# A change to a kernel

A Trainium2 kernel in raw Bass. Each change is traced through the code before it is run; then its result is given, and at the end why.

## The inputs

From the reference program:

~~~python
kernel_name = 'mk_conv_seq_d2_conv_nchw256_7ca1c2'
~~~

The reference program's inputs, by name, type and shape:

~~~text
x: float32 [4, 256, 64, 64]
L0_conv_w1: float32 [16, 256]
L0_conv_b1: float32 [16]
L1_conv_weights: float32 [256, 256, 3, 3]
L1_conv_gamma: float32 [256]
L1_conv_beta: float32 [256]
~~~

## The kernel

This version passes the check below. Parts that the changes do not touch are left out, as marked.

~~~python
from contextlib import ExitStack
import numpy as np
import concourse.bass as bass
from concourse import mybir
F32 = mybir.dt.float32
F32R = mybir.dt.float32r
BF16 = mybir.dt.bfloat16
I16 = mybir.dt.int16
ALU = mybir.AluOpType
ACT = mybir.ActivationFunctionType
AX = mybir.AxisListType
ds = bass.ds
NB, C, H, W = 4, 256, 64, 64
N = H * W
CT = C // 128
KF = 16
SPLIT_A = (1, 1, 2, 2, 1, 3)
SPLIT_B = (1, 2, 1, 2, 3, 1)
KE = KF * len(SPLIT_A)
KS = KE + 3
MT = N // 128
QC = 256
QT = QC // 128
CH = N // QC
GM = 4
G = MT // GM
RP = 4
SC = 512
SCN = QT * N // SC
SL = N // 512
XQ = 4
PROJECT_AT = (2, 4)
WC = 4
DEN = 10.0
EPS = 1e-5
TAPS = 9
PW = W + 2
UR = 16
UN = H // UR
UP = UR // 2
VK = 4
VLEN = VK * CT * UP * PW
PADLEN = CT * (UR + 2) * PW
def items_of(parts):
    out = []
    for g in range(G):
        if "scan" in parts:
            out += [(g, 0, "scan", 0), (g, 0, "scan", 1)]
        if g == 0:
# ... lines 50 to 79 left out
def v_view(t):
    return t[:, 0:VLEN].rearrange("p (k c r w) -> p k c r w", k=VK, c=CT, w=PW)
def pad_view(t):
    return t[:, 0:PADLEN // 2].bitcast(BF16).rearrange("p (c r w) -> p c r w", c=CT, w=PW)
def load_x2(sp, x2d, b, to, sems):
    view = x2d.rearrange("(t p n) -> t p n", p=128, n=CT * QC)
    per = CH // UN
    for k in range(UN):
        for c in range(CT):
            t0 = 1 + b * CH + k * per
            sp.dma_start(to[:, c, k * UR * W:(k + 1) * UR * W].rearrange("p (j n) -> p j n", n=QC),
                         view[t0:t0 + per, :, c * QC:(c + 1) * QC].rearrange("j p n -> p j n")
                         ).then_inc(sems[k], 16)
def sign_unit(nc, act, b, u, r, r_in, due, pads, signed):
    lo, hi = max(u * UR - 1, 0), min((u + 1) * UR + 1, H)
    for k in range(lo // UR, (hi - 1) // UR + 1):
        act.wait_ge(r_in[k], due)
    row = lo - (u * UR - 1)
    for c in range(CT):
        nc.scalar.activation(pads[u % 2][:, c, row:row + hi - lo, 1:1 + W],
                             r[:, c, lo * W:hi * W].rearrange("p (h w) -> p h w", w=W),
                             ACT.Sign).then_inc(signed, 1)
def transform_unit(nc, pad, v, v_done):
    d = [pad[:, :, k:k + 2 * UP - 1:2, :] for k in range(4)]
    nc.gpsimd.tensor_tensor(v[:, 0], d[0], d[2], ALU.subtract)
    nc.gpsimd.tensor_tensor(v[:, 1], d[1], d[2], ALU.add)
    nc.gpsimd.tensor_tensor(v[:, 2], d[2], d[1], ALU.subtract)
    nc.gpsimd.tensor_tensor(v[:, 3], d[1], d[3], ALU.subtract).then_inc(v_done, 1)
def attention(nc, x, w1r, cols, ident, wn, wt, x2d, shared):
    xn, An, Bn, fw, tab, wk, al, sems = shared
    w_in, w_signed, wk_done, al_done, r0_in, pad_zero, signed, v_done = sems
    Fp, f1, f2 = fw[:, 0:512], fw[:, 512:768].bitcast(BF16), fw[:, 768:1024].bitcast(BF16)
    ta, tb = tab[:, 0:512], tab[:, 512:1024]
    pads = [pad_view(fw), pad_view(tab)]
    V = [v_view(An), v_view(Bn)]
    sw = [xn[:, c, TAPS * C:TAPS * C * 3 // 2].bitcast(BF16).rearrange("p (t o) -> p t o", o=C) for c in range(CT)]
    with ExitStack() as ctx:
        def sb(name, shape, dt):
            return ctx.enter_context(nc.sbuf_tensor(name, shape, dt))
        def ps(name, shape, dt=F32):
            return ctx.enter_context(nc.psum_tensor(name, shape, dt))
        def sem(name):
            return ctx.enter_context(nc.semaphore(name))
        xh = sb("xh", [128, MT, C + 2], F32R)
        xl = sb("xl", [128, MT, C], F32R)
        A = sb("A", [128, N], BF16)
        Bq = sb("Bq", [128, N], BF16)
        P = sb("P", [128, 2, GM * QC], F32)
        Ph = sb("Ph", [128, RP, GM, QC], F32R)
        Pl = sb("Pl", [128, RP, GM, QC], F32R)
        w1s = sb("w1s", [128, CT, 128], F32)
        col = sb("col", [128, 8], F32)
        idf = sb("idf", [128, 128], F32)
        idb = sb("idb", [128, 128], BF16)
        pm = sb("pm", [128, SCN], F32)
        negm = sb("negm", [128, QT], F32)
        ms = sb("ms", [128, 3 * QT], BF16)
        mr = sb("mr", [128, 2, QT], F32)
        mrow = sb("mrow", [3 * QT, 128], BF16)
        rd = sb("rd", [128, QT], F32)
        xs = sb("xs", [128, QT, C], F32)
        x2t = sb("x2t", [128, QT, C], F32)
        x2s = sb("x2s", [128, CT, QC], F32)
        pe2 = [ps(f"pe2_{k}", [128, GM * QC]) for k in range(2)]
        acc = [ps(f"acc_{i}", [128, 512]) for i in range(QT)]
        misc = [ps(f"misc_{k}", [128, 512]) for k in range(2)]
        outer_done = sem("outer_done")
        inner_done = sem("inner_done")
        const_in = sem("const_in")
        idb_done = sem("idb_done")
        fill_done = sem("fill_done")
        x_in = [sem(f"x_in{k}") for k in range(XQ)]
        f_filled = sem("f_filled")
        f_copied = sem("f_copied")
        split_step = sem("split_step")
        ab_done = sem("ab_done")
        border_done = sem("border_done")
        scan_filled = sem("scan_filled")
        scan_reduced = sem("scan_reduced")
        neg_done = sem("neg_done")
        ms_step = sem("ms_step")
        ms_done = sem("ms_done")
        m_filled = sem("m_filled")
        m_copied = sem("m_copied")
        m_stored = sem("m_stored")
        xt_filled = sem("xt_filled")
        xh_done = sem("xh_done")
        xl_done = sem("xl_done")
# ... lines 168 to 180 left out
        def _(sp):
            sp.dma_start(w1s[:], w1r.rearrange("(t p) k -> p t k", p=128)).then_inc(const_in, 16)
            sp.dma_start(col[:], cols).then_inc(const_in, 16)
            sp.dma_start(idf[:], ident).then_inc(const_in, 16)
            def load_x(at):
                batch = x[ds(at, C * N)].rearrange("(t p n) -> p t n", p=128, n=N)
                for k in range(XQ):
                    sp.dma_start(xn[:, :, k * (N // XQ):(k + 1) * (N // XQ)],
                                 batch[:, :, k * (N // XQ):(k + 1) * (N // XQ)]).then_inc(x_in[k], 16)
            def store_shift(due, dst):
                sp.wait_ge(m_copied, due)
                sp.dma_start(dst, mrow[:, :]).then_inc(m_stored, 16)
            def store_x2(due, at):
                sp.wait_ge(back_copied, due)
                sp.dma_start(x2d[ds(at, C * QC)].rearrange("(p n) -> p n", p=128),
                             x2s[:, :, :].rearrange("p c n -> p (c n)")).then_inc(x2_stored, 16)
            load_x(0)
            store_shift(1, Bn[KE:KS, 0:QC].rearrange("k (i c) -> k i c", i=QT))
            def ahead(value):
                return value if isinstance(value, int) else sp.snap(value)
            def chunk(b, j, parts):
                t = b * CH + j
                shift_due, back_due, x2_at = ahead(t + 2), ahead(t + 1), ahead(t * (C * QC))
                if "border" in parts:
                    dst = Bn[KE:KS, 0:QC]
                else:
                    dst = Bq[KE:KS, ds(ahead((j + 1) * QC), QC)] if "last" not in parts else None
                if "spread" in parts:
                    spread_due, x_at = ahead((b + 1) * (MT // 2)), ahead((b + 1) * (C * N))
                store_x2(back_due, x2_at)
                if "last" not in parts:
                    store_shift(shift_due, dst.rearrange("k (i c) -> k i c", i=QT))
                if "spread" in parts:
                    sp.wait_ge(xt_filled, spread_due)
                    if isinstance(b, int):
                        for c in range(CT):
                            sp.dma_start(xn[:, c, 0:TAPS * C], wt[c]).then_inc(w_in, 16)
                    else:
                        load_x(x_at)
                if "weights" in parts:
                    sp.wait_ge(w_signed, CT)
                    for c in range(CT):
                        sp.dma_start(xn[:, c, 0:TAPS * C], wn[c]).then_inc(w_in, 16)
                if "alpha" in parts:
                    sp.wait_ge(al_done, CT)
                    sp.wait_ge(wk_done, 1)
                    load_x2(sp, x2d, 0, xn, r0_in)
            walk(sp, chunk)
            store_x2(NB * CH + 1, NB * CH * C * QC)
            sp.wait_ge(x2_stored, 16 * (NB * CH + 1) + 1)
        @block.tensor
        def _(pe):
            pe.wait_ge(const_in, 48)
            pe.wait_ge(idb_done, 1)
            held = {0: None, 1: None}
            def take(bank):
                if held[bank]:
                    pe.wait_ge(*held[bank])
            def project(s, sl, half, bank):
                take(bank)
                for c in range(CT):
                    mm = pe.matmul(misc[bank][:, 0:256], w1s[:, c, :], xn[:, c, ds(sl * 512 + half * 256, 256)],
                                   start=c == 0, stop=c == CT - 1)
                mm.then_inc(f_filled, 1)
                held[bank] = (f_copied, s * 2 + (half + 1))
            def scan(T, i, q0, bank, a, bq):
                take(bank)
                mc = i // QT
                pe.matmul(misc[bank][:], a[0:KE, ds(q0 + (i % QT) * 128, 128)],
                          bq[0:KE, mc * SC:(mc + 1) * SC], start=True, stop=True).then_inc(scan_filled, 1)
                held[bank] = (scan_reduced, T * SCN + i + 1)
            def shift(T, bank):
                pe.wait_ge(ms_done, T + 1)
                take(bank)
                pe.transpose(misc[bank][0:3 * QT, 0:64].bitcast(BF16), ms[:, :], idb[:, :]).then_inc(m_filled, 1)
                held[bank] = (m_copied, T + 1)
            def back(t, bank):
                pe.wait_ge(evac_done, t * 2 + 2)
                take(bank)
                for c in range(CT):
                    for i in range(QT):
                        mm = pe.transpose(misc[bank][:, c * QC + i * 128:c * QC + (i + 1) * 128],
                                          x2t[:, i, c * 128:(c + 1) * 128], idf[:, :])
                mm.then_inc(back_filled, 1)
                held[bank] = (back_copied, t + 1)
            def spread(b, k, bank):
                take(bank)
                for h in range(2):
                    for c in range(CT):
                        m = 2 * k + h
                        mm = pe.transpose(misc[bank][:, h * C + c * 128:h * C + (c + 1) * 128],
                                          xn[:, c, m * 128:(m + 1) * 128], idf[:, :])
                mm.then_inc(xt_filled, 1)
                held[bank] = (xl_done, b * (MT // 2) + k + 1)
            def energy(g, c0):
                for k in range(GM):
                    m = g * GM + k
                    mm = pe.matmul(pe2[g % 2][:, k * QC:(k + 1) * QC], A[0:KS, m * 128:(m + 1) * 128],
                                   Bq[0:KS, ds(c0, QC)], start=True, stop=True)
                mm.then_inc(e_done, 1)
            def attend(t, g, between):
                for i in range(QT):
                    for k in range(GM):
                        between(i * GM + k)
                        if i == 0 and k == 0:
                            pe.wait_ge(pl_done, t * G + (g + 1))
                        if g == 0 and k == 0:
                            pe.wait_ge(evac_done, t * 2 + (i + 1))
                        m = g * GM + k
                        first, last = g == 0 and k == 0, g == G - 1 and k == GM - 1
                        ph = Ph[:, g % RP, k, i * 128:(i + 1) * 128]
                        pl = Pl[:, g % RP, k, i * 128:(i + 1) * 128]
                        pe.matmul(acc[i][:, 0:C + 2], ph, xh[:, m, :], start=first, stop=False)
                        pe.matmul(acc[i][:, 0:C], ph, xl[:, m, :], start=False, stop=False)
                        mm = pe.matmul(acc[i][:, 0:C + 2], pl, xh[:, m, :], start=False, stop=last)
                        if last and i < QT - 1:
                            mm.then_inc(acc_done, 1)
                        if k == GM - 1 and i == QT - 1:
                            mm.then_inc(av_done, 1)
            pe.wait_ge(fill_done, 1)
            for s in range(SL + 1):
                if s < SL:
                    if s % (SL // XQ) == 0:
                        pe.wait_ge(x_in[s // (SL // XQ)], 16)
                    for half in range(2):
                        project(s, s, half, half)
                if s > 0:
                    pe.wait_ge(ab_done, 4 * s + 1)
                    for i in range(QT):
                        scan(0, (s - 1) * QT + i, 0, i % 2, An, Bn)
            shift(0, 0)
            for i in range(SCN):
                scan(1, i, QC, (i + 1) % 2, An, Bn)
            spread(0, 0, 0)
            pe.wait_ge(border_done, 2)
            energy(0, 0)
            spread(0, 1, 1)
            energy(1, 0)
            def chunk(b, j, parts):
                t = b * CH + j
                items = items_of(parts)
                if "last" in parts:
                    held[0], held[1] = (back_copied, t), (m_copied, t + 1)
                elif "spread" in parts:
                    for k in range(2):
                        held[k] = (xl_done, b * (MT // 2) + (k + 1))
                else:
                    for k in range(2):
                        held[k] = (scan_reduced, (t + 1) * SCN + (SCN - 1 + k))
                for g in range(G):
                    if "last" not in parts or g < G - 2:
                        pe.wait_ge(ph_done, t * G + (g + 1))
                        if g < G - 2:
                            energy(g + 2, j * QC)
                        else:
                            if g == G - 2:
                                pe.wait_ge(m_stored, (t + 2) * 16)
                            if "border" in parts and g == G - 2:
                                pe.wait_ge(border_done, (b + 2) * 2)
                            energy(g + 2 - G, 0 if "border" in parts else (j + 1) * QC)
                    def between(slot):
                        for at, kind, k, bank in items[g]:
                            if at != slot:
                                continue
                            if kind == "xt" and "border" in parts:
                                for q in range(XQ):
                                    pe.wait_ge(x_in[q], (b + 2) * 16)
                                spread(b + 1, k, bank)
                            elif kind == "xt":
                                spread(b, 2 * (g + 1) + k, bank)
                            elif kind == "shift":
                                shift(t + 1, bank)
                            elif kind == "back":
                                back(t, bank)
                            elif kind == "project":
                                for q in range(XQ if k == 0 else 0):
                                    pe.wait_ge(x_in[q], (b + 2) * 16)
                                project((b + 1) * SL + (j - 3), j - 3, k, bank)
                            elif "scan_next" in parts:
                                scan(t + 2, 2 * g + k, (j - (CH - 2)) * QC, bank, An, Bn)
                            else:
                                scan(t + 2, 2 * g + k, (j + 2) * QC, bank, A, Bq)
                        if slot == 0 and "spread" in parts:
                            pe.wait_ge(xl_done, b * (MT // 2) + 2 * (g + 1))
                    attend(t, g, between)
# ... lines 366 to 369 left out
        def _(act):
            def exps(q, g):
                act.wait_ge(e_done, q + 1)
                if not (isinstance(q, int) and q < 2):
                    act.wait_ge(pl_done, q - 1)
                nc.scalar.activation(P[:, g % 2, :], pe2[g % 2][:], ACT.Exp)
                if not (isinstance(q, int) and q < 2):
                    act.wait_ge(av_done, q - 1)
                nc.scalar.activation(Ph[:, g % RP, :, :].rearrange("p k n -> p (k n)"), pe2[g % 2][:],
                                     ACT.Exp).then_inc(ph_done, 1)
            def project(s, half, bank):
                n = slice(half * 256, (half + 1) * 256)
                act.wait_ge(f_filled, s * 2 + (half + 1))
                if not (isinstance(s, int) and s == 0):
                    act.wait_ge(ab_done, s * 4 + (2 * half - 1))
                nc.scalar.activation(Fp[0:KS, n], misc[bank][0:KS, 0:256], ACT.Identity, bias=col[0:KS, 0:1])
                nc.scalar.activation(f1[0:KS, n], misc[bank][0:KS, 0:256], ACT.Identity,
                                     bias=col[0:KS, 0:1]).then_inc(f_copied, 1)
            def spread(b, k, bank, seen):
                act.wait_ge(xt_filled, b * (MT // 2) + k + 1)
                act.wait_ge(xs_done, seen + 1)
                nc.scalar.copy(xh[:, 2 * k:2 * k + 2, 0:C],
                               misc[bank][:].rearrange("p (m c) -> p m c", m=2)).then_inc(xh_done, 1)
            def back(t, bank):
                act.wait_ge(back_filled, t + 1)
                act.wait_ge(x2_stored, t * 16 + 1)
                nc.scalar.copy(x2s[:, :, :].rearrange("p c n -> p (c n)"), misc[bank][:]).then_inc(back_copied, 1)
            act.wait_ge(const_in, 48)
            for s in range(SL):
                for half in range(2):
                    project(s, half, half)
            for k in range(2):
                spread(0, k, k, 0)
                exps(k, k)
            def chunk(b, j, parts):
                t = b * CH + j
                items = items_of(parts)
                for g in range(G):
                    if "last" not in parts or g < G - 2:
                        exps(t * G + (g + 2), (g + 2) % G)
                    for _, kind, k, bank in items[g]:
                        if kind == "xt" and "border" in parts:
                            spread(b + 1, k, bank, b * CH + 2)
                        elif kind == "xt":
                            spread(b, 2 * (g + 1) + k, bank, b * CH)
                        elif kind == "back":
                            back(t, bank)
                        elif kind == "project":
                            project((b + 1) * SL + (j - 3), k, bank)
                    if "weights" in parts and g in (2, 4):
                        act.wait_ge(w_in, 16 * CT)
                        c = g // 4
                        nc.scalar.activation(sw[c].rearrange("p t o -> p (t o)"), xn[:, c, 0:TAPS * C],
                                             ACT.Sign).then_inc(w_signed, 1)
                    if "last" in parts and g >= G - 2:
                        act.wait_ge(pad_zero, 2)
                        sign_unit(nc, act, 0, g - (G - 2), xn, r0_in, 32, pads, signed)
            walk(act, chunk)
            back(NB * CH, 0)
        @block.vector
        def _(dve):
            dve.wait_ge(const_in, 48)
            nc.vector.memset(x2t[:], 0.0).then_inc(evac_done, 2)
            nc.vector.memset(f2[:], 0.0).then_inc(ab_done, 1)
            nc.vector.tensor_copy(idb[:], idf[:]).then_inc(idb_done, 1)
            def split_parts(s, half):
                n = slice(half * 256, (half + 1) * 256)
                dve.wait_ge(f_copied, s * 2 + (half + 1))
                dve.wait_ge(ab_done, s * 4 + (2 * half + 1))
                nc.vector.scalar_tensor_tensor(f2[0:KS, n], f1[0:KS, n], -1.0, Fp[0:KS, n],
                                               ALU.mult, ALU.add).then_inc(split_step, 1)
                nc.vector.scalar_tensor_tensor(ta[0:KS, n], f1[0:KS, n], col[0:KS, 1:2], Fp[0:KS, n],
                                               ALU.mult, ALU.add).then_inc(split_step, 1)
                nc.vector.scalar_tensor_tensor(tb[0:KS, n], f1[0:KS, n], col[0:KS, 3:4], Fp[0:KS, n],
                                               ALU.mult, ALU.add).then_inc(split_step, 1)
            def split_rows(s, sl, half):
                n = slice(half * 256, (half + 1) * 256)
                dve.wait_ge(split_step, s * 6 + (3 * half + 3))
                nc.vector.scalar_tensor_tensor(An[0:KS, ds(sl * 512 + half * 256, 256)], f2[0:KS, n],
                                               col[0:KS, 2:3], ta[0:KS, n], ALU.mult, ALU.add).then_inc(ab_done, 1)
                nc.vector.scalar_tensor_tensor(Bn[0:KS, ds(sl * 512 + half * 256, 256)], f2[0:KS, n],
                                               col[0:KS, 4:5], tb[0:KS, n], ALU.mult, ALU.add).then_inc(ab_done, 1)
            def scan(T, i, bank):
                dve.wait_ge(scan_filled, T * SCN + (i + 1))
                nc.vector.tensor_reduce(pm[:, i:i + 1], misc[bank][:], AX.X, ALU.max).then_inc(scan_reduced, 1)
                if i == SCN - 1:
                    dve.wait_ge(scan_reduced, T * SCN + SCN)
                    dve.wait_ge(ms_done, T)
                    nc.vector.tensor_reduce(negm[:], pm[:].rearrange("p (k i) -> p i k", i=QT), AX.X, ALU.max,
                                            negate=True).then_inc(neg_done, 1)
            def shift(T, bank):
                dve.wait_ge(m_filled, T + 1)
                dve.wait_ge(m_stored, T * 16)
                nc.vector.tensor_copy(mrow[:, :], misc[bank][0:3 * QT, 0:64].bitcast(BF16)).then_inc(m_copied, 1)
            def border(b, t):
                dve.wait_ge(ab_done, (b + 1) * (4 * SL) + 1)
                dve.wait_ge(m_stored, (t + 1) * 16)
                nc.vector.tensor_copy(A[0:KS, :], An[0:KS, 0:N]).then_inc(border_done, 1)
                nc.vector.tensor_copy(Bq[0:KS, :], Bn[0:KS, 0:N]).then_inc(border_done, 1)
            def spread(b, k, bank):
                dve.wait_ge(xh_done, b * (MT // 2) + k + 1)
                nc.vector.tensor_tensor(xl[:, 2 * k:2 * k + 2, :], misc[bank][:].rearrange("p (m c) -> p m c", m=2),
                                        xh[:, 2 * k:2 * k + 2, 0:C].bitcast(F32), ALU.subtract).then_inc(xl_done, 1)
            def lower(q, g):
                dve.wait_ge(ph_done, q + 1)
                nc.vector.tensor_tensor(Pl[:, g % RP, :, :].rearrange("p k n -> p (k n)"), P[:, g % 2, :],
                                        Ph[:, g % RP, :, :].rearrange("p k n -> p (k n)").bitcast(F32),
                                        ALU.subtract).then_inc(pl_done, 1)
            def evacuate(t, i):
                if i < QT - 1:
                    dve.wait_ge(acc_done, t + 1)
                else:
                    dve.wait_ge(av_done, t * G + (G + 2))
                nc.vector.reciprocal(rd[:, i:i + 1], acc[i][:, C:C + 1]).then_inc(rd_done, 1)
                dve.wait_ge(rd_done, t * 2 + (i + 1))
                dve.wait_ge(xs_done, t + 2)
                dve.wait_ge(back_filled, t + 1)
                nc.vector.scalar_tensor_tensor(x2t[:, i, :], acc[i][:, 0:C], rd[:, i:i + 1], xs[:, i, :],
                                               ALU.mult, ALU.add).then_inc(evac_done, 1)
            def make_weights():
                dve.wait_ge(w_signed, CT)
                for c in range(CT):
                    rows = [sw[c][:, 3 * k:3 * k + 3, :] for k in range(3)]
                    nc.vector.tensor_copy(wk[:, c, 0, :, :], rows[0])
                    nc.vector.tensor_copy(wk[:, c, 3, :, :], rows[2])
                    nc.vector.tensor_tensor(wk[:, c, 1, :, :], rows[0], rows[2], ALU.add).then_inc(outer_done, 1)
                    dve.wait_ge(outer_done, c + 1)
                    nc.vector.tensor_tensor(wk[:, c, 2, :, :], wk[:, c, 1, :, :], rows[1],
                                            ALU.subtract).then_inc(inner_done, 1)
                    dve.wait_ge(inner_done, c + 1)
                    last = nc.vector.tensor_tensor(wk[:, c, 1, :, :], wk[:, c, 1, :, :], rows[1], ALU.add)
                last.then_inc(wk_done, 1)
            for s in range(SL):
                for half in range(2):
                    split_parts(s, half)
                    split_rows(s, s, half)
                for i in range(QT):
                    scan(0, s * QT + i, i % 2)
            shift(0, 0)
            for i in range(SCN):
                scan(1, i, (i + 1) % 2)
            border(0, 0)
            for k in range(2):
                spread(0, k, k)
            lower(0, 0)
            def chunk(b, j, parts):
                t = b * CH + j
                items = items_of(parts)
                for g in range(G):
                    for _, kind, k, bank in items[g]:
                        if kind == "scan":
                            scan(t + 2, 2 * g + k, bank)
                    if "last" not in parts or g < G - 1:
                        lower(t * G + (g + 1), (g + 1) % G)
                    for _, kind, k, bank in items[g]:
                        if kind == "xt" and "border" in parts:
                            spread(b + 1, k, bank)
                        elif kind == "xt":
                            spread(b, 2 * (g + 1) + k, bank)
                        elif kind == "shift":
                            shift(t + 1, bank)
                    if "project" in parts and g - 1 in PROJECT_AT:
                        split_parts((b + 1) * SL + (j - 3), PROJECT_AT.index(g - 1))
                    if "project" in parts and g - 2 in PROJECT_AT:
                        split_rows((b + 1) * SL + (j - 3), j - 3, PROJECT_AT.index(g - 2))
                    if "border" in parts and g == G - 3:
                        dve.wait_ge(e_done, (t + 1) * G)
                        border(b + 1, t + 1)
                    if g == G - 1:
                        for i in range(QT):
                            evacuate(t, i)
                    if "weights" in parts and g == G - 1:
                        make_weights()
                    if "alpha" in parts and g in (1, 3):
                        dve.wait_ge(w_in, 16 * 2 * CT)
                        c = g // 3
                        nc.vector.tensor_reduce(al[:, c:c + 1], xn[:, c, 0:TAPS * C], AX.X, ALU.add,
                                                apply_absolute_value=True).then_inc(al_done, 1)
            walk(dve, chunk)
        @block.gpsimd
        def _(pool):
            nc.gpsimd.memset(xh[:, :, C:C + 2].bitcast(F32), DEN).then_inc(fill_done, 1)
            pool.wait_ge(fill_done, 1)
            nc.gpsimd.memset(mr[:], 0.0).then_inc(av_done, 2)
            nc.gpsimd.memset(xs[:], 0.0).then_inc(xs_done, 1)
            nc.gpsimd.memset(x2s[:], 0.0).then_inc(x2_stored, 1)
            pool.wait_ge(av_done, 2)
            def parts_of_max(T):
                pool.wait_ge(neg_done, T + 1)
                pool.wait_ge(m_filled, T)
                nc.gpsimd.tensor_tensor(ms[:, 0:QT], negm[:], mr[:, 1, :], ALU.add).then_inc(ms_step, 1)
                pool.wait_ge(ms_step, T * 3 + 1)
                nc.gpsimd.tensor_tensor(mr[:, 0, :], negm[:], ms[:, 0:QT], ALU.subtract).then_inc(ms_step, 1)
                pool.wait_ge(ms_step, T * 3 + 2)
                nc.gpsimd.tensor_tensor(ms[:, QT:2 * QT], mr[:, 0, :], mr[:, 1, :], ALU.add).then_inc(ms_step, 1)
                pool.wait_ge(ms_step, T * 3 + 3)
                nc.gpsimd.tensor_tensor(ms[:, 2 * QT:3 * QT], mr[:, 0, :], ms[:, QT:2 * QT],
                                        ALU.subtract).then_inc(ms_done, 1)
            parts_of_max(0)
            def chunk(b, j, parts):
                t = b * CH + j
                if "last" not in parts:
                    parts_of_max(t + 1)
                pool.wait_ge(evac_done, t * 2 + 2)
                if "spread" in parts:
                    pool.wait_ge(xl_done, b * (MT // 2) + 2)
                else:
                    pool.wait_ge(xl_done, (b + 1) * (MT // 2))
                nc.gpsimd.tensor_tensor(xs[:], xh[:, ds(j * QT, QT), 0:C].bitcast(F32),
                                        xl[:, ds(j * QT, QT), :].bitcast(F32), ALU.add).then_inc(xs_done, 1)
                if "last" in parts:
                    for k in range(2):
                        nc.gpsimd.memset((fw, tab)[k][:], 0.0).then_inc(pad_zero, 1)
                    for u in range(2):
                        pool.wait_ge(signed, CT * (u + 1))
                        transform_unit(nc, pads[u], V[u], v_done)
            walk(pool, chunk)
def convolution(nc, gb, x2d, out, shared):
    SLOT = (0, 1, 2, 0)
    LAST = (1, 2, 3, 0)
    PIECE = UR * W
    xn, An, Bn, fw, tab, wk, al, sems = shared
    w_in, w_signed, wk_done, al_done, r0_in, pad_zero, signed, v_done = sems
    pads = [pad_view(fw), pad_view(tab)]
    V = [v_view(An), v_view(Bn)]
    z = [t[:, 0:2 * PIECE].bitcast(F32) for t in (An, Bn)]
    with ExitStack() as ctx:
        def sb(name, shape, dt):
            return ctx.enter_context(nc.sbuf_tensor(name, shape, dt))
        def sem(name):
            return ctx.enter_context(nc.semaphore(name))
        xr = [xn, sb("xr1", [128, CT, N], F32), sb("xr2", [128, CT, N], F32)]
        Y = sb("Y", [128, CT, NB * N], I16)
# ... lines 603 to 610 left out
        pm = [[ctx.enter_context(nc.psum_tensor(f"pm{o}_{k}", [128, UP * W], F32)) for k in range(VK)]
# ... lines 612 to 614 left out
        m_filled = sem("conv_filled")
# ... lines 616 to 629 left out
        SM = (lambda k: sm[:, k, :])
        ORDER = (1, 2, 0, 3)
        @block.sync
        def _(sp):
            sp.dma_start(g2[:], gb).then_inc(g_in, 16)
            load_x2(sp, x2d, 1, xr[1], r_in[1])
            load_x2(sp, x2d, 2, xr[2], r_in[2])
            sp.wait_ge(signed, CT * UN)
            load_x2(sp, x2d, 3, xr[0], r_in[0])
            n = 0
            for b in LAST:
                slot = SLOT[b] if b else 1
                for c in range(CT):
                    for k in range(UN):
                        n += 1
                        sp.wait_ge(r_done, n)
                        sp.dma_start(out[b, c * 128:(c + 1) * 128, k * PIECE:(k + 1) * PIECE],
                                     xr[slot][:, c, k * PIECE:(k + 1) * PIECE]).then_inc(stored, 16)
                if b == LAST[0]:
                    sp.wait_ge(stored, 16 * n)
                    load_x2(sp, x2d, 0, xr[1], r_in[1])
            sp.wait_ge(stored, 16 * n)
        @block.gpsimd
        def _(pool):
            nc.gpsimd.memset(plus[:], 0.0).then_inc(y_done, 2)
            nc.gpsimd.memset(none[:], 0.0).then_inc(none_done, 1)
            pool.wait_ge(none_done, 1)
            def unit(U, u, edges):
                pool.wait_ge(m_filled, (U - 1) * (VK * CT))
                if u == 0:
                    nc.gpsimd.tensor_tensor(pads[0][:, :, 0:1, :], none[:], none[:], ALU.add).then_inc(edge_done, 1)
                    pool.wait_ge(edge_done, edges)
                if u == UN - 1:
                    nc.gpsimd.tensor_tensor(pads[1][:, :, UR + 1:UR + 2, :], none[:], none[:],
                                            ALU.add).then_inc(edge_done, 1)
                    pool.wait_ge(edge_done, edges)
                pool.wait_ge(signed, U * CT + CT)
                transform_unit(nc, pads[u % 2], V[u % 2], v_done)
            unit(2, 2, 0)
            unit(3, 3, 1)
            with pool.Fori(1, NB) as b:
                for u in range(UN):
                    unit(b * UN + u, u, b * 2 + (0 if u == 0 else 1))
        @block.scalar
        def _(act):
            for U in range(NB * UN):
                if U + 2 < NB * UN:
                    b, u = divmod(U + 2, UN)
                    act.wait_ge(v_done, U + 1)
                    sign_unit(nc, act, b, u, xr[SLOT[b]], r_in[SLOT[b]], 64 if b == 3 else 32, pads, signed)
                for o in range(CT):
                    n = U * CT + o
                    act.wait_ge(m_filled, VK * n + 1)
                    nc.scalar.copy(m1[:, o, :], pm[o][1][:]).then_inc(m1_done, 1)
            act.wait_ge(root_in, 1)
            nc.scalar.activation(SM(3), SM(2), ACT.Sqrt).then_inc(root_done, 1)
            act.wait_ge(coef_done, 2)
            act.wait_ge(m_filled, NB * UN * CT * VK)
            n = 0
            for b in LAST:
                for c in range(CT):
                    for k in range(UN):
                        if n >= 2:
                            act.wait_ge(r_done, n - 1)
                        nc.scalar.activation(z[n % 2], Y[:, c, b * N + k * PIECE:b * N + (k + 1) * PIECE],
                                             ACT.Identity, scale=sm[:, 7, c:c + 1],
                                             bias=sm[:, 9, c:c + 1]).then_inc(z_done, 1)
                        n += 1
        @block.tensor
        def _(pe):
            pe.wait_ge(wk_done, 1)
            with pe.Fori(0, NB * UN // 2) as h:
                for u in range(2):
                    pe.wait_ge(v_done, h * 2 + (u + 1))
                    for o in range(CT):
                        pe.wait_ge(y_done, h * (2 * CT) + (u * CT + o + 1))
                        for k in ORDER:
                            for c in range(CT):
                                for dx in range(3):
                                    mm = pe.matmul(pm[o][k][:], wk[:, c, k, dx, o * 128:(o + 1) * 128],
                                                   V[u][:, k, c, :, dx:dx + W],
                                                   start=c == 0 and dx == 0, stop=c == CT - 1 and dx == 2)
                            mm.then_inc(m_filled, 1)
        @block.vector
        def _(dve):
            with dve.Fori(0, NB * UN // 2) as h:
                for u in range(2):
                    for o in range(CT):
                        n = u * CT + o
                        y = Y[:, o, ds(h * (2 * PIECE) + u * PIECE, PIECE)]
                        rows = y.rearrange("p (r two w) -> p r two w", two=2, w=W)
                        dve.wait_ge(m1_done, h * (2 * CT) + (n + 1))
                        dve.wait_ge(m_filled, h * (2 * CT * VK) + (n * VK + 2))
                        nc.vector.tensor_tensor(plus[:], pm[o][2][:], m1[:, o, :], ALU.add).then_inc(half_done, 1)
                        nc.vector.tensor_tensor(minus[:], m1[:, o, :], pm[o][2][:],
                                                ALU.subtract).then_inc(half_done, 1)
                        dve.wait_ge(half_done, h * (4 * CT) + (2 * n + 2))
                        dve.wait_ge(m_filled, h * (2 * CT * VK) + (n * VK + 3))
                        nc.vector.scalar_tensor_tensor(
                            rows[:, :, 0, :], plus[:].rearrange("p (r w) -> p r w", w=W), 0.5,
                            pm[o][0][:].rearrange("p (r w) -> p r w", w=W), ALU.mult, ALU.add)
                        dve.wait_ge(m_filled, h * (2 * CT * VK) + (n * VK + 4))
                        nc.vector.scalar_tensor_tensor(
                            rows[:, :, 1, :], minus[:].rearrange("p (r w) -> p r w", w=W), 0.5,
                            pm[o][3][:].rearrange("p (r w) -> p r w", w=W), ALU.mult, ALU.subtract
                        ).then_inc(y_done, 1)
                        dve.wait_ge(y_done, h * (2 * CT) + (n + 3))
                        for k in range(2):
                            nc.vector.bn_stats(st[:, o, ds(h * 4 + (u * 2 + k), 1), :].rearrange("p a s -> p (a s)"),
                                               Y[:, o, ds(h * (2 * PIECE) + (u * PIECE + k * 512), 512)]
                                               ).then_inc(stats_done, 1)
            dve.wait_ge(stats_done, NB * UN * CT * 2)
            dve.wait_ge(al_done, CT)
            dve.wait_ge(g_in, 16)
            count = [0]
            def then(ins):
                count[0] += 1
                ins.then_inc(step, 1)
                dve.wait_ge(step, count[0])
            for c in range(CT):
                then(nc.vector.bn_aggr(mv[:, c, :], st[:, c, :, :].rearrange("p a s -> p (a s)")))
            then(nc.vector.tensor_scalar(SM(0), al[:], 1.0 / (C * TAPS), None, ALU.mult))
            then(nc.vector.tensor_tensor(SM(1), SM(0), mv[:, :, 1], ALU.mult))
            then(nc.vector.tensor_tensor(SM(10), SM(1), SM(0), ALU.mult))
            nc.vector.tensor_scalar(SM(2), SM(10), EPS, None, ALU.add).then_inc(root_in, 1)
            dve.wait_ge(root_done, 1)
            then(nc.vector.reciprocal(SM(4), SM(3)))
            then(nc.vector.tensor_tensor(SM(5), SM(4), SM(0), ALU.mult))
            then(nc.vector.tensor_tensor(SM(7), SM(5), g2[:, 0:2], ALU.mult))
            then(nc.vector.tensor_tensor(SM(8), SM(7), mv[:, :, 0], ALU.mult))
            nc.vector.tensor_tensor(SM(9), g2[:, 2:4], SM(8), ALU.subtract).then_inc(coef_done, 2)
            n = 0
            for b in LAST:
                slot = SLOT[b] if b else 1
                for c in range(CT):
                    for k in range(UN):
                        n += 1
                        dve.wait_ge(z_done, n)
                        dve.wait_ge(r_in[slot][k], 64 if b in (3, 0) else 32)
                        r = xr[slot][:, c, k * PIECE:(k + 1) * PIECE]
                        nc.vector.tensor_tensor(r, z[(n - 1) % 2], r, ALU.add).then_inc(r_done, 1)
def build(nc, x, w1r, cols, ident, wn, wt, gb, x2d, out):
    with ExitStack() as ctx:
        def sb(name, shape, dt):
            return ctx.enter_context(nc.sbuf_tensor(name, shape, dt))
        def sem(name):
            return ctx.enter_context(nc.semaphore(name))
        xn = sb("xn", [128, CT, N], F32)
        An = sb("An", [128, VLEN], BF16)
        Bn = sb("Bn", [128, VLEN], BF16)
        fw = sb("fw", [128, PADLEN // 2], F32)
        tab = sb("tab", [128, PADLEN // 2], F32)
        wk = sb("wk", [128, CT, VK, 3, C], BF16)
        al = sb("al", [128, CT], F32)
        sems = (sem("w_in"), sem("w_signed"), sem("wk_done"), sem("al_done"),
                [sem(f"r_in0_{k}") for k in range(UN)], sem("pad_zero"), sem("signed"), sem("v_done"))
        shared = (xn, An, Bn, fw, tab, wk, al, sems)
        attention(nc, x, w1r, cols, ident, wn, wt, x2d, shared)
        convolution(nc, gb, x2d, out, shared)
def kernel(x, L0_conv_w1, L0_conv_b1, L1_conv_weights, L1_conv_gamma, L1_conv_beta):
# ... lines 790 to 812 left out
    args = [nc.dram_tensor(n, a.shape, F32, kind="ExternalInput").ap() for n, a in arrays.items()]
    args.append(nc.dram_tensor("x2", ((NB * CH + 1) * C * QC,), F32, kind="Internal").ap())
    args.append(nc.dram_tensor("out", (NB, C, N), F32, kind="ExternalOutput").ap())
# ... lines 816 to 818 left out
~~~

## The check

Each version is built for the chip and then run in the instruction-level simulator with its race detector on. The run must end, and the outputs must be finite and agree with the reference within bounds. A version can fail by a data race, a semaphore race, a deadlock, NaN or inf, wrong values, a read of memory that it has not written, or a refusal by the build. The simulator fills memory that was never written with NaN and refuses most reads of bytes that still belong to an earlier tile.

## Change 1, to the kernel above

~~~diff
--- before.py
+++ after.py
@@ -28,7 +28,7 @@
 SC = 512
 SCN = QT * N // SC
 SL = N // 512
-XQ = 4
+XQ = SL
 PROJECT_AT = (2, 4)
 WC = 4
 DEN = 10.0
@@ -137,12 +137,15 @@
         mr = sb("mr", [128, 2, QT], F32)
         mrow = sb("mrow", [3 * QT, 128], BF16)
         rd = sb("rd", [128, QT], F32)
+        warm = sb("warm", [128, 1], F32)
         xs = sb("xs", [128, QT, C], F32)
         x2t = sb("x2t", [128, QT, C], F32)
         x2s = sb("x2s", [128, CT, QC], F32)
         pe2 = [ps(f"pe2_{k}", [128, GM * QC]) for k in range(2)]
         acc = [ps(f"acc_{i}", [128, 512]) for i in range(QT)]
         misc = [ps(f"misc_{k}", [128, 512]) for k in range(2)]
+        banks = misc + acc + [pe2[1]]
+        SHIFT0 = 4
         outer_done = sem("outer_done")
         inner_done = sem("inner_done")
         const_in = sem("const_in")
@@ -152,6 +155,9 @@
         f_filled = sem("f_filled")
         f_copied = sem("f_copied")
         split_step = sem("split_step")
+        first_tb = sem("first_tb")
+        first_b = sem("first_b")
+        warm_done = sem("warm_done")
         ab_done = sem("ab_done")
         border_done = sem("border_done")
         scan_filled = sem("scan_filled")
@@ -195,7 +201,8 @@
                 sp.dma_start(x2d[ds(at, C * QC)].rearrange("(p n) -> p n", p=128),
                              x2s[:, :, :].rearrange("p c n -> p (c n)")).then_inc(x2_stored, 16)
             load_x(0)
-            store_shift(1, Bn[KE:KS, 0:QC].rearrange("k (i c) -> k i c", i=QT))
+            sp.wait_ge(border_done, 2)
+            store_shift(1, Bq[KE:KS, 0:QC].rearrange("k (i c) -> k i c", i=QT))
             def ahead(value):
                 return value if isinstance(value, int) else sp.snap(value)
             def chunk(b, j, parts):
@@ -232,7 +239,7 @@
         def _(pe):
             pe.wait_ge(const_in, 48)
             pe.wait_ge(idb_done, 1)
-            held = {0: None, 1: None}
+            held = {k: None for k in range(5)}
             def take(bank):
                 if held[bank]:
                     pe.wait_ge(*held[bank])
@@ -246,13 +253,13 @@
             def scan(T, i, q0, bank, a, bq):
                 take(bank)
                 mc = i // QT
-                pe.matmul(misc[bank][:], a[0:KE, ds(q0 + (i % QT) * 128, 128)],
+                pe.matmul(banks[bank][:, 0:SC], a[0:KE, ds(q0 + (i % QT) * 128, 128)],
                           bq[0:KE, mc * SC:(mc + 1) * SC], start=True, stop=True).then_inc(scan_filled, 1)
                 held[bank] = (scan_reduced, T * SCN + i + 1)
             def shift(T, bank):
                 pe.wait_ge(ms_done, T + 1)
                 take(bank)
-                pe.transpose(misc[bank][0:3 * QT, 0:64].bitcast(BF16), ms[:, :], idb[:, :]).then_inc(m_filled, 1)
+                pe.transpose(banks[bank][0:3 * QT, 0:64].bitcast(BF16), ms[:, :], idb[:, :]).then_inc(m_filled, 1)
                 held[bank] = (m_copied, T + 1)
             def back(t, bank):
                 pe.wait_ge(evac_done, t * 2 + 2)
@@ -300,21 +307,29 @@
             pe.wait_ge(fill_done, 1)
             for s in range(SL + 1):
                 if s < SL:
-                    if s % (SL // XQ) == 0:
-                        pe.wait_ge(x_in[s // (SL // XQ)], 16)
-                    for half in range(2):
-                        project(s, s, half, half)
+                    pe.wait_ge(x_in[s], 16)
+                    if s >= 2:
+                        pe.wait_ge(f_copied, 2 * (s - 1))
+                    for c in range(CT):
+                        mm = pe.matmul(pe2[s % 2][:, 0:512], w1s[:, c, :], xn[:, c, s * 512:(s + 1) * 512],
+                                       start=c == 0, stop=c == CT - 1)
+                    mm.then_inc(f_filled, 2)
                 if s > 0:
                     pe.wait_ge(ab_done, 4 * s + 1)
-                    for i in range(QT):
-                        scan(0, (s - 1) * QT + i, 0, i % 2, An, Bn)
-            shift(0, 0)
+                    pe.wait_ge(first_b, s)
+                    for i in range((s - 1) * QT, s * QT):
+                        scan(0, i, 0, i % 4, An, Bn)
+            for k in range(2):
+                spread(0, k, k)
             for i in range(SCN):
-                scan(1, i, QC, (i + 1) % 2, An, Bn)
-            spread(0, 0, 0)
-            pe.wait_ge(border_done, 2)
-            energy(0, 0)
-            spread(0, 1, 1)
+                if i == 2:
+                    pe.wait_ge(f_copied, 2 * SL)
+                    shift(0, SHIFT0)
+                scan(1, i, QC, 2 + i % 2, An, Bn)
+                if i == SCN // 2 + 1:
+                    pe.wait_ge(border_done, 2)
+                    pe.wait_ge(m_stored, 16)
+                    energy(0, 0)
             energy(1, 0)
             def chunk(b, j, parts):
                 t = b * CH + j
@@ -395,11 +410,29 @@
                 act.wait_ge(x2_stored, t * 16 + 1)
                 nc.scalar.copy(x2s[:, :, :].rearrange("p c n -> p (c n)"), misc[bank][:]).then_inc(back_copied, 1)
             act.wait_ge(const_in, 48)
-            for s in range(SL):
-                for half in range(2):
-                    project(s, half, half)
+            nc.scalar.activation(warm[:], col[:, 0:1], ACT.Exp).then_inc(warm_done, 1)
+            for s in range(SL + 1):
+                if s < SL:
+                    act.wait_ge(f_filled, 2 * s + 2)
+                    if s > 0:
+                        act.wait_ge(split_step, 6 * s)
+                        act.wait_ge(first_tb, s)
+                    bank = pe2[s % 2][0:KS, 0:512]
+                    nc.scalar.activation(Fp[0:KS, :], bank, ACT.Identity, bias=col[0:KS, 0:1])
+                    nc.scalar.activation(f1[0:KS, :], bank, ACT.Identity, bias=col[0:KS, 0:1]).then_inc(f_copied, 2)
+                if s > 0:
+                    n = slice((s - 1) * 512, s * 512)
+                    act.wait_ge(ab_done, 4 * s + 1)
+                    last = nc.scalar.copy(A[0:KS, n], An[0:KS, n])
+                    if s == SL:
+                        last.then_inc(border_done, 1)
+                    act.wait_ge(first_b, s)
+                    last = nc.scalar.copy(Bq[0:KS, n], Bn[0:KS, n])
+                    if s == SL:
+                        last.then_inc(border_done, 1)
             for k in range(2):
                 spread(0, k, k, 0)
+            for k in range(2):
                 exps(k, k)
             def chunk(b, j, parts):
                 t = b * CH + j
@@ -451,7 +484,7 @@
                                                col[0:KS, 4:5], tb[0:KS, n], ALU.mult, ALU.add).then_inc(ab_done, 1)
             def scan(T, i, bank):
                 dve.wait_ge(scan_filled, T * SCN + (i + 1))
-                nc.vector.tensor_reduce(pm[:, i:i + 1], misc[bank][:], AX.X, ALU.max).then_inc(scan_reduced, 1)
+                nc.vector.tensor_reduce(pm[:, i:i + 1], banks[bank][:, 0:SC], AX.X, ALU.max).then_inc(scan_reduced, 1)
                 if i == SCN - 1:
                     dve.wait_ge(scan_reduced, T * SCN + SCN)
                     dve.wait_ge(ms_done, T)
@@ -460,7 +493,7 @@
             def shift(T, bank):
                 dve.wait_ge(m_filled, T + 1)
                 dve.wait_ge(m_stored, T * 16)
-                nc.vector.tensor_copy(mrow[:, :], misc[bank][0:3 * QT, 0:64].bitcast(BF16)).then_inc(m_copied, 1)
+                nc.vector.tensor_copy(mrow[:, :], banks[bank][0:3 * QT, 0:64].bitcast(BF16)).then_inc(m_copied, 1)
             def border(b, t):
                 dve.wait_ge(ab_done, (b + 1) * (4 * SL) + 1)
                 dve.wait_ge(m_stored, (t + 1) * 16)
@@ -500,17 +533,27 @@
                     last = nc.vector.tensor_tensor(wk[:, c, 1, :, :], wk[:, c, 1, :, :], rows[1], ALU.add)
                 last.then_inc(wk_done, 1)
             for s in range(SL):
-                for half in range(2):
-                    split_parts(s, half)
-                    split_rows(s, s, half)
-                for i in range(QT):
-                    scan(0, s * QT + i, i % 2)
-            shift(0, 0)
+                dve.wait_ge(f_copied, 2 * s + 2)
+                if s > 0:
+                    dve.wait_ge(first_b, s)
+                nc.vector.scalar_tensor_tensor(f2[0:KS, :], f1[0:KS, :], -1.0, Fp[0:KS, :],
+                                               ALU.mult, ALU.add).then_inc(split_step, 3)
+                nc.vector.scalar_tensor_tensor(ta[0:KS, :], f1[0:KS, :], col[0:KS, 1:2], Fp[0:KS, :],
+                                               ALU.mult, ALU.add).then_inc(split_step, 3)
+                dve.wait_ge(split_step, 6 * s + 6)
+                nc.vector.scalar_tensor_tensor(An[0:KS, s * 512:(s + 1) * 512], f2[0:KS, :], col[0:KS, 2:3],
+                                               ta[0:KS, :], ALU.mult, ALU.add).then_inc(ab_done, 4)
+                if s > 0:
+                    for i in range((s - 1) * QT, s * QT):
+                        scan(0, i, i % 4)
+            for i in range((SL - 1) * QT, SL * QT):
+                scan(0, i, i % 4)
             for i in range(SCN):
-                scan(1, i, (i + 1) % 2)
-            border(0, 0)
-            for k in range(2):
-                spread(0, k, k)
+                if i == 2:
+                    shift(0, SHIFT0)
+                    for k in range(2):
+                        spread(0, k, k)
+                scan(1, i, 2 + i % 2)
             lower(0, 0)
             def chunk(b, j, parts):
                 t = b * CH + j
@@ -565,6 +608,15 @@
                 pool.wait_ge(ms_step, T * 3 + 3)
                 nc.gpsimd.tensor_tensor(ms[:, 2 * QT:3 * QT], mr[:, 0, :], ms[:, QT:2 * QT],
                                         ALU.subtract).then_inc(ms_done, 1)
+            pool.wait_ge(const_in, 48)
+            for s in range(SL):
+                pool.wait_ge(f_copied, 2 * s + 2)
+                nc.gpsimd.scalar_tensor_tensor(tb[0:KS, :], f1[0:KS, :], col[0:KS, 3:4], Fp[0:KS, :],
+                                               ALU.mult, ALU.add).then_inc(first_tb, 1)
+                pool.wait_ge(first_tb, s + 1)
+                pool.wait_ge(split_step, 6 * s + 3)
+                nc.gpsimd.scalar_tensor_tensor(Bn[0:KS, s * 512:(s + 1) * 512], f2[0:KS, :], col[0:KS, 4:5],
+                                               tb[0:KS, :], ALU.mult, ALU.add).then_inc(first_b, 1)
             parts_of_max(0)
             def chunk(b, j, parts):
                 t = b * CH + j
~~~

### Trace

1. The hunks, in order.
 - `XQ = SL` makes 8 input pieces of 512 columns and 8 `x_in` semaphores.
 - `warm` is a new [128,1] F32 tensor. `banks = misc + acc + [pe2[1]]` has indices 0 to 4, and `SHIFT0 = 4`.
 - `first_tb`, `first_b` and `warm_done` are new semaphores.
 - SP waits `border_done` 2 and stores the first shift into `Bq` instead of `Bn`.
 - PE gets a `held` of five entries, scan and shift through `banks`, one 512-wide projection per slab into `pe2[s % 2]`, and a reordered prologue.
 - ACT gets a warm-up Exp, whole-slab copies, and the copies into `A` and `Bq`.
 - DVE makes `f2`, `ta` and `An` only, lags its scans by a slab, and moves its shift and spreads.
 - Pool makes `tb` and `Bn`.

2. Constants: KE=96, KS=99, SCN=16, SL=8, MT=32, G=8. PSUM is pe2 2×2 banks, acc 2, misc 2: 8 in all, unchanged. `banks[4]` is `pe2[1]`; `[:, 0:SC]` is 512 fp32, one bank. `warm` adds little space.

3. Do the semaphore totals still meet the later waits?
 - `f_filled` +2 per slab gives 16; the next `project(8,…)` waits 17.
 - `f_copied` is 16 likewise.
 - `split_step` is 6 per slab, 48; the later wait is 48+3.
 - `ab_done` is 1+4·8=33; `split_parts(8, 0)` waits 33, and the border for b=1 waits 65=33+32.
 - `x_in[q]` waits (b+2)*16 over `range(XQ)`, with one DMA per piece per batch.
All agree.

4. Are the projections safe in `pe2`? At s=2 PE waits `f_copied` 2, so ACT has copied slab 0 out of `pe2[0]`. At s=7 it waits 12, covering slab 5. ACT at s waits `f_filled` 2s+2. Overwriting Fp/f1 needs `split_step` 6s (DVE's readers of slab s-1) and `first_tb` s (Pool's reader). Closed.

5. `f2` passes between DVE and Pool. Pool waits `split_step` 6s+3, met by the `f2` increment alone, since `ta` follows it on DVE. DVE rewrites `f2` after `first_b` s, so Pool's slab s-1 read is over. The old wait on the `f2` memset went with `split_parts`. Does anything replace it? PE waits `idb_done`, whose copy follows the memset on DVE, and `f_copied` depends on PE. Closed.

6. Same-engine overwrites remain: DVE's `f2(s+1)` and `ta(s+1)` after `An(s)` reads them, and Pool's `tb(s+1)` after `Bn(s)` reads it. For DVE the Trainium skill says queues are strict FIFO and an unheld next op may start earlier; a read precedes a later instruction's write in one stream, and its measured hazards are reads after writes. For Pool it says each core proceeds in order on its own 16 partitions, and here both instructions use partitions 0 to 98, so the same core reads then writes. Reads after writes are guarded by `split_step` 6s+6 and `first_tb` s+1. Likewise `scan(1,0)` writes `pm[:,0]` after the `negm` reduce read it on the same queue. A residual doubt about the detector stays, not a demonstrated fault.

7. First scan. For s=1 PE waits `ab_done` 5 and `first_b` 1, then scans i=0,1 into misc 0,1. For s=3, i=4,5 reuse misc after `scan_reduced` 1 and 2. For s=8, i=14,15 use acc after 11 and 12. DVE in trip s consumes slab s-1, and the last pair after the loop. Order is 0 to 15 on both sides, with matching banks `i % 4`.

8. Spreads take misc 0 and 1 after `scan_reduced` 13 and 14. `scan(1,0)` and `scan(1,1)` take acc after 15 and 16. At i=2 PE waits `f_copied` 16, so `pe2[1]` is free, and `shift` waits `ms_done` 1.

9. Deadlock? `ms_done` needs `neg_done` 1, made by DVE's `scan(0,15)`, and Pool's finished slabs. DVE then runs `scan(1,0)`, `scan(1,1)`, shift, spreads. The spreads need `xh_done`, so ACT past its trip 8, which needs only `ab_done` 33 and `first_b` 8; `xs_done` 1 comes from Pool's memset. PE's `scan(1,4)` waits `scan_reduced` 19, made after the spreads. After i=9 PE waits `m_stored` 16, which SP gives after `border_done` 2 and `m_copied` 1, both independent of PE beyond i=2. No cycle.

10. Does `energy(1,0)` overwrite the shift still being read? `m_stored` 16 follows the DMA, which follows `m_copied` 1, so DVE's read of `pe2[1]` is over. `energy(0,0)` on `pe2[0]` follows `f_copied` 16.

11. Who fills `A` and `Bq`? ACT copies [0:99, 512·(s-1):512·s] for s=1..8 after `ab_done` 4s+1 and `first_b` s. The two increments at s=8 come after all earlier copies on a FIFO engine. SP then overwrites `Bq[96:99, 0:256]`, and PE waits `m_stored` 16 before reading it. `Bn` rows 96 to 98 now keep the projection's values, but scans read only 0:KE and later batches rewrite them. DVE's later border increments follow PE's and SP's waits through the chunk chain.

12. Does attend overwrite an acc bank still being reduced? PE waits `pl_done` 1; `lower(0, 0)` follows `scan(1,15)` and its `scan_reduced` 32 wait on DVE. Misc banks enter chunk 0 with held (xl_done, 1) and (xl_done, 2), the spreads' own. If chunk 0 is the spread chunk, that fits; `walk` and parts of `items_of` are left out.

13. Removed waits: DVE's later writes to `tb` and `Bn` need Pool's slab 7 finished. `scan(0,14)` on PE waited `first_b` 8, and DVE waited its `scan_filled`. ACT's `project(8,…)` follows its own `first_b` 8 wait.

14. Legality: Pool's `scalar_tensor_tensor` operands are all SBUF, with an F32 [99,1] scalar; the Trainium skill does not list this instruction for the engine. `warm` is written and never read, and `col` is loaded before it (`const_in` 48). Matmuls write 512 fp32, one bank.

15. Weighing: no fault was found. The riskiest access is the shift through `pe2[1]` between the last projection and `energy(1,0)`, closed by `pe.wait_ge(f_copied, 2 * SL)` and `pe.wait_ge(m_stored, 16)`. The remaining doubts are step 6's same-queue overwrites and the Pool instruction's acceptance. The forecast is a pass.

Verdict before the run: it passes the check (chance of passing: 81 in 100).

### Result

The version was refused by the build.

~~~text
ValueError: I-7440: Engine Pool is invalid for TensorScalarPtr instruction. Must be DVE. A scalar_tensor_tensor runs only on the Vector engine (DVE), and the compiler refuses the program. Use nc.vector.scalar_tensor_tensor
  line 868, in kernel: build(nc, *args)
  line 839, in build: attention(nc, x, w1r, cols, ident, wn, wt, x2d, shared)
  line 592, in attention: @block.gpsimd
  line 614, in _: nc.gpsimd.scalar_tensor_tensor(tb[0:KS, :], f1[0:KS, :], col[0:KS, 3:4], Fp[0:KS, :],
~~~

## Trying a fix

The build refuses `nc.gpsimd.scalar_tensor_tensor`: the error for I-7440 says this instruction, TensorScalarPtr, must be on DVE. Line 614 is the Pool write of `tb`; change 1 set it off by moving that operation and the `Bn` operation to Pool. The build stops at the first, so the `Bn` call two waits later would be refused as well. Step 14 raised the doubt about acceptance without settling it. All other printed `scalar_tensor_tensor` calls are on `nc.vector`. A repair must run both operations on DVE and keep the counts: one `first_tb` and one `first_b` per slab, which ACT, PE and DVE wait for. Changing only the engine name inside Pool's block would leave Pool's waits guarding DVE's instructions, so both belong in DVE's slab loop.

~~~diff
--- before.py
+++ after.py
@@ -541,7 +541,12 @@
                 nc.vector.scalar_tensor_tensor(ta[0:KS, :], f1[0:KS, :], col[0:KS, 1:2], Fp[0:KS, :],
                                                ALU.mult, ALU.add).then_inc(split_step, 3)
+                nc.vector.scalar_tensor_tensor(tb[0:KS, :], f1[0:KS, :], col[0:KS, 3:4], Fp[0:KS, :],
+                                               ALU.mult, ALU.add).then_inc(first_tb, 1)
                 dve.wait_ge(split_step, 6 * s + 6)
                 nc.vector.scalar_tensor_tensor(An[0:KS, s * 512:(s + 1) * 512], f2[0:KS, :], col[0:KS, 2:3],
                                                ta[0:KS, :], ALU.mult, ALU.add).then_inc(ab_done, 4)
+                dve.wait_ge(first_tb, s + 1)
+                nc.vector.scalar_tensor_tensor(Bn[0:KS, s * 512:(s + 1) * 512], f2[0:KS, :], col[0:KS, 4:5],
+                                               tb[0:KS, :], ALU.mult, ALU.add).then_inc(first_b, 1)
                 if s > 0:
                     for i in range((s - 1) * QT, s * QT):
@@ -609,13 +614,4 @@
                 nc.gpsimd.tensor_tensor(ms[:, 2 * QT:3 * QT], mr[:, 0, :], ms[:, QT:2 * QT],
                                         ALU.subtract).then_inc(ms_done, 1)
-            pool.wait_ge(const_in, 48)
-            for s in range(SL):
-                pool.wait_ge(f_copied, 2 * s + 2)
-                nc.gpsimd.scalar_tensor_tensor(tb[0:KS, :], f1[0:KS, :], col[0:KS, 3:4], Fp[0:KS, :],
-                                               ALU.mult, ALU.add).then_inc(first_tb, 1)
-                pool.wait_ge(first_tb, s + 1)
-                pool.wait_ge(split_step, 6 * s + 3)
-                nc.gpsimd.scalar_tensor_tensor(Bn[0:KS, s * 512:(s + 1) * 512], f2[0:KS, :], col[0:KS, 4:5],
-                                               tb[0:KS, :], ALU.mult, ALU.add).then_inc(first_b, 1)
             parts_of_max(0)
             def chunk(b, j, parts):
~~~

Both operations are now on the engine the message names, and every semaphore total stays. `split_step` 6s+6 guards `f2`, `first_tb` s+1 guards `tb`, and `first_b` s, the slab's last result, precedes the next overwrites of `f2`, `ta` and `tb`. DVE waits only for its own earlier work there, so no cycle appears. What remains is a fault the refusal hid, such as `scan(1,0)` rewriting `pm` without a wait on `neg_done`, or something in the left-out lines. Chance of passing: 77 in 100.

The patched version failed with a data race.

~~~text
RaceCondition: Single-core race (core 0)
WRITE(pm) without proper synchronization with prior op READ(pm) which is DVE instruction #60, but this WRITE is only synchronized with DVE instructions through #59.
Prior Instruction I-5932 : DVE TensorReduce wait:S[ms_done]>=0 out=[dt.float32@negm_set:[[2, 128], [1, 2]]] in=[dt.float32@pm_set:[[16, 128], [1, 2], [2, 8]]] op=AluOpType.max axis=AxisListType.X negate=True  update:S[neg_done]++1
Current Instruction I-5934 : DVE TensorReduce wait:S[scan_filled]>=17 out=[dt.float32@pm_set:[[16, 128], [1, 1]]] in=[dt.float32@acc_0_set:[[512, 128], [1, 512]]] op=AluOpType.max axis=AxisListType.X  update:S[scan_reduced]++1
~~~

### A second try, on top of the first

The first fault is gone: the build now accepts the program, and a race that the refusal hid shows. `scan(0,15)` ends with the `negm` reduce, I-5932, which reads all of `pm`. The next DVE access, I-5934, is `scan(1,0)` writing `pm[:,0]`; its wait for `scan_filled` 17 proves DVE only through #59, not #60. Before change 1, PE ran `shift(0, 0)` before `scan(1,0)`, and its `ms_done` 1 followed `neg_done` 1. Change 1 moved the shift to i=2, which dropped that order; step 7 missed it and step 6 left it as a doubt. The same slip can recur at `scan(2,0)`: `energy(0, 0)` no longer follows the second `negm`. A wait for `neg_done` T at i=0 inside `scan` covers every pass.

~~~diff
--- before.py
+++ after.py
@@ -484,4 +484,6 @@
                                                col[0:KS, 4:5], tb[0:KS, n], ALU.mult, ALU.add).then_inc(ab_done, 1)
             def scan(T, i, bank):
+                if i == 0:
+                    dve.wait_ge(neg_done, T)
                 dve.wait_ge(scan_filled, T * SCN + (i + 1))
                 nc.vector.tensor_reduce(pm[:, i:i + 1], banks[bank][:, 0:SC], AX.X, ALU.max).then_inc(scan_reduced, 1)
~~~

Each pass adds one to `neg_done`, so when `scan(T,0)` is reached exactly T increments have been issued, all earlier on DVE. The wait therefore cannot deadlock, later increments follow it, and it puts the `pm` read before the write in the prologue and in the chunks. The other slab overwrites already wait for `first_b`, and `f2` in the next batch follows `scan_filled` counts made after `first_b` 8. A further hidden race in the later chunks or left-out lines remains possible. Chance of passing: 83 in 100.

The patched version passed the check.

The run confirms, by simulation and not on a chip, that the two edits together cure the refusal and the `pm` race. The change gives up Pool's share of the split: `tb` and `Bn` run on DVE. "its wait for `scan_filled` 17 proves DVE only through #59" is false: that count proves `scan(0,14)`; #59 comes from DVE's `scan_reduced` 16 wait. The `scan(2,0)` risk rests on the left-out `items_of`; no run tested it without the wait. "step 7 missed it" names the wrong step: step 7 is about the first pass only, and step 8 is the one that puts `scan(1,0)` before the shift without asking about `pm`. "A repair must run both operations on DVE" is stricter than the message, which bars the instruction `scalar_tensor_tensor` from Pool and not the arithmetic.

## Why change 1 failed

The rule is the build's: a `scalar_tensor_tensor` runs only on DVE, and no semaphore value, shape or order enters into that refusal. In the printed parts of the passing kernel each such call is on `nc.vector`, and Pool's compute calls are `memset` and `tensor_tensor`.

The second rule is the race detector's: when one DVE instruction overwrites what an earlier DVE instruction reads, queue order is not counted as synchronization. A wait or an explicit drain has to cover the reader. The `neg_done` wait gives that order; no run here shows whether a chip would overwrite `pm` too early without it. The old prologue got that cover from PE's `shift(0, 0)`, which stood before the second pass of scans.

On a chip. The build refuses this version, so no program exists and nothing reaches a chip.

The trace in hindsight. Step 14 went wrong. It checked the memory and dtype of Pool's operands and left open whether the engine has the instruction; step 15 repeated the doubt and forecast a pass.

Step 6 also closed too easily. It let queue order stand for a wait at `scan(1,0)`, where the run then reported a race. The same reasoning covered two more places in change 1. DVE's wait for Pool's `first_b` s did not cover its own `An` reading `f2` and `ta`, and Pool's `tb` followed `Bn` with no wait for `first_b`. No run tested those two. In the patched version `Bn` comes after `An` on DVE, so `first_b` s covers all three buffers.

Step 5 holds: the `ta` increment comes after the `f2` increment that `split_step` 6s+3 counts.

To carry over. When a change moves a call from one engine to another, check that the target engine accepts that instruction at all before tracing semaphores. An instruction that the passing code issues only on `nc.vector` is an open question on Pool, not a detail. When a change reorders code on any engine, also look for the wait that used to stand between a read and a later overwrite on the same engine.
